# A change to a kernel

A Trainium2 kernel in Tile for eight cores. Each change is traced through the code before it is run; then its result is given, and at the end why.

## The inputs

From the reference program:

~~~python
kernel_name = 'mk_prb_d1_jaxref_r8_1b6516'
~~~

The reference program's inputs, by name, type and shape, before any split over the cores:

~~~text
L0_attn_hidden_states: bfloat16 [8, 256, 256]
L0_attn_W_in: bfloat16 [256, 8512]
L0_attn_conv_w: bfloat16 [4352, 4]
L0_attn_conv_b: bfloat16 [4352]
L0_attn_A: bfloat16 [64]
L0_attn_D: bfloat16 [64]
L0_attn_dt_bias: bfloat16 [64]
L0_attn_norm_w: bfloat16 [4096]
L0_attn_W_out: bfloat16 [4096, 256]
L0_ffn_W1: bfloat16 [6, 1024, 256]
L0_ffn_B1: bfloat16 [6, 1024]
L0_ffn_W2: bfloat16 [6, 256, 1024]
L0_ffn_B2: bfloat16 [6, 256]
L0_ffn_LN_G: bfloat16 [5, 256]
L0_ffn_LN_B: bfloat16 [5, 256]
~~~

## The kernel

This version passes the check below.

~~~python
import numpy as np
import ml_dtypes
import concourse.bass as bass
import concourse.tile as tile
from concourse import mybir
from concourse.replica_groups import PhysicalAddress, get_dma_mask_from_physical, logical_to_physical_core_id
BF = mybir.dt.bfloat16
F32 = mybir.dt.float32
AF = mybir.ActivationFunctionType
OP = mybir.AluOpType
GROUPS = [list(range(8))]
EPS = 1e-5
def input_shard_spec():
    c8 = ("core_a", "core_b", "hbm")
    return {
        "L0_attn_hidden_states": (c8, None, None),
        "L0_ffn_W1": (None, c8, None),
        "L0_ffn_W2": (None, None, c8),
    }
def _consts():
    p = np.arange(128)
    ident = np.eye(128, dtype=np.float32)
    mask = (p[:, None] <= p[None, :]).astype(np.float32)
    neg = np.where(p[:, None] < p[None, :], -1e30, 0.0).astype(np.float32)
    sel = np.zeros((128, 8), np.float32)
    for i in range(128):
        if i % 32 < 24:
            sel[i, i % 8] = -1.0
    return np.concatenate([ident, mask, sel, neg, np.tile(np.eye(32, dtype=np.float32), (4, 1))], axis=1).astype(ml_dtypes.bfloat16)
LAT = 0.12
def _patterns():
    hi = (np.arange(512) % 128 >= 64).astype(np.float32)
    c = np.ones((128, 512), np.float32)
    c[27::32] = -1e30 * hi
    lo = np.broadcast_to((np.arange(256) % 128 < 64).astype(np.float32), (64, 256))
    return c.astype(ml_dtypes.bfloat16), np.ascontiguousarray(lo).astype(ml_dtypes.bfloat16)
class Job:
    __slots__ = ("eng", "cost", "fn", "deps", "alloc", "free", "prio", "aset", "batch", "lat", "end", "start", "n")
    def __init__(self, eng, cost, fn, deps, alloc, free, prio, aset, batch, lat):
        self.eng, self.cost, self.fn, self.deps = eng, cost, fn, [d for d in deps if d is not None]
        self.alloc, self.free, self.prio, self.aset, self.batch, self.lat = alloc, free, prio, aset, batch, lat
        self.end = self.start = None
class Plan:
    def __init__(self, slots):
        self.jobs = []
        self.slots = {k: [0.0] * n for k, n in slots.items()}
        self.left = {}
    def job(self, eng, cost, fn, deps=(), alloc=(), free=(), prio=50, aset=None, batch=None, lat=LAT):
        j = Job(eng, cost, fn, deps, alloc, free, prio, aset, batch, lat)
        j.n = len(self.jobs)
        self.jobs.append(j)
        if batch is not None:
            self.left[batch] = self.left.get(batch, 0) + 1
        return j
    def run(self):
        t_eng = {}
        cur_set, lock, mode = None, None, None
        todo, outs, wait, rdy = [], {}, {}, {}
        for j in self.jobs:
            ds = set(j.deps)
            wait[j] = len(ds)
            for d in ds:
                outs.setdefault(d, []).append(j)
            if not ds:
                todo.append(j)
                rdy[j] = 0.0
        order = []
        while todo:
            best = {}
            for j in todo:
                est = max(t_eng.get(j.eng, 0.0), rdy[j])
                ok = True
                for p in j.alloc:
                    if not self.slots[p]:
                        ok = False
                        break
                    est = max(est, min(self.slots[p]))
                if not ok:
                    continue
                key = est
                if j.eng == "P" and j.aset != mode:
                    key = est + 0.1
                if j.eng == "A":
                    if lock is not None and j.batch != lock and j.aset is not None:
                        continue
                    if j.aset is not None and j.aset != cur_set and j.batch is None:
                        key = est + 1.5
                b = best.get(j.eng)
                now = t_eng.get(j.eng, 0.0)
                k = (max(key, now + 0.15), j.prio, j.n)
                if b is None or k < b[0]:
                    best[j.eng] = (k, est, j)
            assert best, [(j.n, j.eng) for j in todo][:20]
            k, est, j = min(best.values(), key=lambda v: (v[1], v[0]))
            cost = j.cost
            if j.eng == "A" and j.aset is not None and j.aset != cur_set:
                cost += 1.29
                cur_set = j.aset
            if j.eng == "P" and j.aset != mode:
                cost += 0.11
                mode = j.aset
            if j.batch is not None:
                self.left[j.batch] -= 1
                lock = j.batch if self.left[j.batch] else None
            for p in j.alloc:
                self.slots[p].remove(min(self.slots[p]))
            j.start = est
            j.end = est + cost
            t_eng[j.eng] = j.end
            for p in j.free:
                self.slots[p].append(j.end + j.lat)
            todo.remove(j)
            order.append(j)
            for o in outs.get(j, ()):
                wait[o] -= 1
                if not wait[o]:
                    rdy[o] = max([0.0] + [d.end + (d.lat if d.eng != o.eng else 0.02) for d in o.deps])
                    todo.append(o)
        self.finish = max(j.end for j in order)
        for j in order:
            if j.fn is not None:
                j.fn()
        return order
def bc(ap, shape):
    return ap.to_broadcast(shape)
def kernel(tc: tile.TileContext, ins: dict, outs: list) -> None:
    nc = tc.nc
    V, S, G, T = nc.vector, nc.scalar, nc.gpsimd, nc.tensor
    x_in = ins["L0_attn_hidden_states"]
    Wi = ins["L0_attn_W_in"]
    out = outs[0]
    csg_d, ilo_d = (nc.inline_tensor(a, name=n) for a, n in zip(_patterns(), ("csg_d", "ilo_d")))
    cst_d = nc.inline_tensor(_consts(), name="cst_d")
    from contextlib import ExitStack
    es = ExitStack()
    with es:
        P = es.enter_context(tc.tile_pool(name="persist", bufs=1))
        WP = es.enter_context(tc.tile_pool(name="wp", bufs=4))
        R2 = es.enter_context(tc.tile_pool(name="rot", bufs=2))
        H1 = es.enter_context(tc.tile_pool(name="hp", bufs=1))
        DG = es.enter_context(tc.tile_pool(name="dgp", bufs=4))
        U4P = es.enter_context(tc.tile_pool(name="u4p", bufs=2))
        WQ = es.enter_context(tc.tile_pool(name="wqp", bufs=1))
        R3 = es.enter_context(tc.tile_pool(name="rot3", bufs=3))
        DR = es.enter_context(tc.tile_pool(name="dr", bufs=1, space=bass.MemoryType.DRAM))
        BIG = es.enter_context(tc.tile_pool(name="big", bufs=2, space=bass.MemoryType.PSUM))
        MED = es.enter_context(tc.tile_pool(name="med", bufs=2, space=bass.MemoryType.PSUM))
        FF = es.enter_context(tc.tile_pool(name="ff", bufs=2, space=bass.MemoryType.PSUM))
        SSDP = lambda n: 60 + 2 * n
        U4G = (3, 4, 6, 5, 7)
        plan = Plan({"U4": 1, "WQ": 1, "d4": 1, "WP": 4, "BIG": 2, "MED": 2, "FF": 2, "u": 3, "E": 3, "g1": 3, "dg": 4, "M": 2, "h": 1})
        J = plan.job
        pe = lambda cols: cols * 0.52e-3
        def pt(shape, dt, name):
            return P.tile(shape, dt, name=name)
        x0 = pt([128, 2, 256], BF, "x0")
        cst = pt([128, 424], BF, "cst")
        ident = cst[:, 0:128]
        mask = cst[:, 128:256]
        sel = cst[:, 256:264]
        neg = cst[:, 264:392]
        st1 = pt([124, 128], BF, "st1")
        st2 = pt([34, 512], BF, "st2")
        st4 = pt([128, 128], BF, "st4")
        st5 = pt([8, 128], BF, "st5")
        w4 = pt([128, 136], BF, "w4")
        I4 = cst[:, 392:424]
        st3 = pt([10, 128], BF, "st3")
        Ah = pt([64, 1], BF, "Ah")
        dtb = pt([64, 1], BF, "dtb")
        Dbc = pt([128, 64], BF, "Dbc")
        b2 = pt([6, 256], BF, "b2")
        wst = U4P.tile([128, 4, 1040], BF, tag="U4", name="U4")[:].rearrange("p g x -> p (g x)")
        w1s = wst[:, 0:1536].rearrange("p (i d) -> p i d", i=6)
        w2s = wst[:, 1536:3072].rearrange("p (i a h) -> p i a h", i=6, a=2)
        w16 = pt([128, 2, 320], BF, "w16")
        wo = pt([128, 32, 256], BF, "wo")
        ones = pt([128, 1], BF, "ones")
        zt = pt([128, 512], BF, "zt")
        neghalf = pt([128, 1], F32, "neghalf")
        identf = pt([64, 64], F32, "identf")
        xn = pt([128, 2, 256], BF, "xn")
        xnT = pt([128, 2, 256], BF, "xnT")
        pc = pt([128, 134], F32, "pc")
        cw = pt([128, 34, 4], BF, "cw")
        Dc = pt([128, 32], F32, "Dc")
        mine = {}
        wff = [pt([128, 8, 2, 4, 128], BF, f"wff{i}") for i in range(3)]
        dtT = pt([64, 256], F32, "dtT")
        Af = pt([64, 1], F32, "Af")
        csg = pt([128, 2, 256], BF, "csg")
        mov = pt([128, 2, 8, 256], BF, "mov")
        dtt = pt([128, 2, 64], F32, "dtt")
        xT = pt([128, 34, 256], BF, "xT")
        dtx = pt([128, 2, 4096], BF, "dtx")
        cbm = pt([128, 3, 128], BF, "cbm")
        sz = pt([128, 32, 256], BF, "sz")
        fin0 = pt([128, 2, 256], F32, "fin0")
        fin = xn
        csd = DR.tile([8, 4, 8, 256], BF, name="csd")
        yg = sz
        sq = xT
        b1c = pc[:, 0:48]
        cbc = pc[:, 48:82]
        nwc = pc[:, 82:114]
        gc = pc[:, 114:124]
        lbc = pc[:, 124:134]
        SP = nc.sync
        DL = 1.6
        gate = [None]
        def dma(**kw):
            ins_ = SP.dma_start(**kw)
            if gate[0] is not None:
                tc.add_manual_dep(ins_.ins, gate[0].name, mybir.DependencyInfo(
                    mybir.DependencyClass.Sync, mybir.DependencyReason.DATA), reason="send first")
                gate[0] = None
        def load(kb, fn, deps=(), alloc=(), prio=50, eng="SP", n=1):
            return J(eng, max(kb / 330.0, 0.75 * n), fn, deps, alloc, (), prio, lat=DL)
        j_x = load(128, lambda: dma(out=x0[:], in_=x_in[0].rearrange("(a p) d -> p a d", p=128)), prio=0)
        j_cst = load(100, lambda: dma(out=cst[:], in_=cst_d[:, :]), prio=1)
        small = []
        def ld_small():
            q = nc.scalar
            q.dma_start(st2[:], ins["L0_attn_conv_w"][:, :].rearrange("(r p) k -> r (p k)", p=128))
            q.dma_start(st1[48:82, :], ins["L0_attn_conv_b"][:].rearrange("(r p) -> r p", p=128))
            q.dma_start(st1[0:48, :], ins["L0_ffn_B1"][:, :].rearrange("i (r p) -> (i r) p", p=128))
            q.dma_start(st1[82:114, :], ins["L0_attn_norm_w"][:].rearrange("(r p) -> r p", p=128))
            q.dma_start(st1[114:124, :], ins["L0_ffn_LN_G"][:, :].rearrange("i (r p) -> (i r) p", p=128))
            q.dma_start(st3[:], ins["L0_ffn_LN_B"][:, :].rearrange("i (r p) -> (i r) p", p=128))
            q.dma_start(dtb[:], ins["L0_attn_dt_bias"][:].rearrange("(p o) -> p o", o=1))
            q.dma_start(Ah[:], ins["L0_attn_A"][:].rearrange("(p o) -> p o", o=1))
        j_sm = J("A", 0.6, ld_small, prio=0, lat=6.2)
        def ld_w12(j):
            dma(out=w2s[:, 2 * j:2 * j + 2].rearrange("p i a h -> p (i a) h"),
                in_=ins["L0_ffn_W2"][2 * j:2 * j + 2].rearrange("i (a p) h -> p (i a) h", p=128))
            dma(out=w1s[:, 2 * j:2 * j + 2], in_=ins["L0_ffn_W1"][2 * j:2 * j + 2].rearrange("i h d -> h i d"))
        Wv = Wi[:, :].rearrange("(a p) c -> p a c", p=128)
        wc = {}
        def ld_w(c):
            if c == 16:
                t = w16
                n = 320
            else:
                t = WP.tile([128, 2, 512], BF, tag="w", name="w")
                n = 512
            dma(out=t[:], in_=Wv[:, :, c * 512:c * 512 + n])
            wc[c] = t
        j_w = {}
        j_w12 = {}
        chunks = []
        ORD = [0, 2, 1, 3, 4, 6, 5, 7]
        for g in ORD:
            chunks += [8 + g, g]
        def ldw(c, prio):
            j_w[c] = load(264 if c < 16 else 165, lambda: ld_w(c), alloc=["WP"] if c < 16 else [], prio=prio)
        ldw(16, 3)
        j_w12[0] = load(264, lambda: ld_w12(0), prio=2, n=2)
        for k in range(4):
            ldw(chunks[k], 4 + k)
        j_b2 = load(6, lambda: dma(out=b2[:], in_=ins["L0_ffn_B2"][:, :]), prio=9)
        def ld_w4():
            cv = ins["L0_attn_conv_w"][:, :].rearrange("(G c) k -> G (c k)", c=32)
            dma(out=st4[:], in_=cv[0:128])
            dma(out=st5[:], in_=cv[128:136])
        j_st4 = load(40, ld_w4, prio=10, n=2)
        j_w12[1] = load(264, lambda: ld_w12(1), prio=9, n=2)
        for k in range(4, 8):
            ldw(chunks[k], 6 + k)
        j_w12[2] = load(264, lambda: ld_w12(2), prio=15, n=2)
        for k in range(8, 16):
            ldw(chunks[k], 12 + k)
        j_D = load(32, lambda: dma(out=Dbc[:], in_=ins["L0_attn_D"][:].partition_broadcast(128)), prio=17)
        j_wo = []
        for k in range(4):
            def f(k=k):
                dma(out=wo[:, 8 * k:8 * k + 8, :], in_=
                             ins["L0_attn_W_out"][1024 * k:1024 * (k + 1), :].rearrange("(r p) d -> p r d", p=128))
            j_wo.append(load(524, f, prio=40 + k))
        def consts():
            V.memset(ones[:], 1.0)
            V.memset(neghalf[:], -0.5)
            V.memset(zt[:], 0.0)
        j_c0 = J("V", 0.25, consts, prio=0)
        def f_warm():
            wt = BIG.tile([128, 2, 512], F32, tag="big", name="warm")
            for k in range(10):
                T.matmul(wt[:, k % 2, :], zt[:, 0:128], zt[:], start=True, stop=True)
        J("P", 4.3, f_warm, [j_c0], ["BIG"], ["BIG"], prio=0)
        def f_csg():
            dma(out=csg[:], in_=csg_d[:, :].rearrange("p (r t) -> p r t", r=2))
            dma(out=csd[:, 3, :, :], in_=ilo_d[:, :].rearrange("(g e) t -> g e t", g=8))
        j_csg = J("SP", 1.6, f_csg, prio=16)
        j_c1 = J("V", 0.1, lambda: V.tensor_copy(identf[:], cst[0:64, 0:64]), [j_cst], prio=5)
        def ve_of(var_ap, tag, scale):
            ve = R3.tile([128, 1], F32, tag="ve" + tag, name="ve")
            V.tensor_scalar(ve[:], var_ap, scale, EPS, OP.mult, OP.add)
            return ve
        def pow_of(ve, tag):
            rs = R3.tile([128, 1], F32, tag="rs" + tag, name="rs")
            G.tensor_tensor(rs[:], ve[:], neghalf[:], OP.pow)
            return rs
        def layernorm_jobs(src, dst, deps, prio, free=(), src_fn=None):
            box = {}
            def f1():
                s = src()
                st = R3.tile([128, 6], F32, tag="bst", name="bst")
                V.bn_stats(st[:], s)
                ag = R3.tile([128, 2], F32, tag="bag", name="bag")
                V.bn_aggr(ag[:], st[:])
                box["ag"] = ag
                box["ve"] = ve_of(ag[:, 1:2], "l", 1.0)
            def f2():
                box["rs"] = pow_of(box["ve"], "l")
            def f3():
                V.tensor_scalar(dst(), src(), box["ag"][:, 0:1], box["rs"][:], OP.subtract, OP.mult)
            a = J("V", 0.73, f1, deps, prio=prio)
            b = J("G", 0.51, f2, [a], prio=prio)
            return J("V", 0.45, f3, [b], free=free, prio=prio)
        j_xnT = []
        for a in range(2):
            ln = layernorm_jobs(lambda a=a: x0[:, a, :], lambda a=a: xn[:, a, :], [j_x, j_c0], 1)
            box = {}
            def ft(a=a, box=box):
                tp = FF.tile([128, 2, 128], BF, tag="ff", name="tp")
                for d in range(2):
                    T.transpose(tp[:, d, :], xn[:, a, 128 * d:128 * d + 128], ident)
                box["tp"] = tp
            jt = J("P", 0.2, ft, [ln, j_cst], ["FF"], prio=1)
            j_xnT.append(J("V", 0.25, lambda a=a, box=box: V.tensor_copy(xnT[:, :, 128 * a:128 * a + 128], box["tp"][:]),
                           [jt], free=["FF"], prio=1))
        def vecs():
            vp = MED.tile([128, 512], BF, tag="med", name="vp")
            T.transpose(vp[:, 0:124], st1[:, :], ident[0:124, 0:124])
            T.transpose(vp[:, 124:134], st3[:, :], ident[0:10, 0:10])
            st2v = st2[:].rearrange("r (p k) -> r k p", k=4)
            for k in range(4):
                T.transpose(vp[:, 134 + 34 * k:168 + 34 * k], st2v[:, k, :], ident[0:34, 0:34])
            B["vp"] = vp
        B = {}
        j_vp = J("P", 0.4, vecs, [j_sm, j_cst], ["MED"], prio=2)
        def vecs2():
            vp = B["vp"]
            V.tensor_copy(cw[:].rearrange("p r k -> p k r"), vp[:, 134:270].rearrange("p (k r) -> p k r", k=4))
            V.tensor_copy(pc[:], vp[:, 0:134])
        j_pc = J("V", 0.45, vecs2, [j_vp], free=["MED"], prio=2)
        def dcs():
            Dv = Dbc[:].rearrange("p (c two) -> p two c", two=2)
            V.tensor_copy(Dc[0:64, :], Dv[0:64, 0, :])
            V.tensor_copy(Dc[64:128, :], Dv[64:128, 1, :])
        j_dc = J("V", 0.3, dcs, [j_sm, j_D], prio=60)
        cc = es.enter_context(tc.collective(replica_groups=GROUPS, shared_outs=[w[:] for w in wff], sems=3)) if False else None
        j_ff = []
        bcs = {}
        for j in range(3):
            last = None
            cps = []
            for l in range(2):
                box = {}
                def f1(j=j, l=l, box=box):
                    i = 2 * j + l
                    wp = MED.tile([128, 4, 128], BF, tag="med", name="wp")
                    for d in range(2):
                        T.transpose(wp[:, d, :], w1s[:, i, 128 * d:128 * d + 128], ident)
                        T.transpose(wp[:, 2 + d, :], w2s[:, i, d, :], ident)
                    box["wp"] = wp
                def f2(j=j, l=l, box=box):
                    if l == 0:
                        mine[j] = R2.tile([128, 2, 4, 128], BF, tag="mine", name="mine")
                    V.tensor_copy(mine[j][:, l], box["wp"][:])
                jt = J("P", 0.28, f1, [j_w12[j], j_cst], ["MED"], ["U4"] if (j, l) == (2, 1) else (), prio=3)
                cps.append(J("V", 0.35, f2, [jt], free=["MED"], prio=3))
            def ft(j=j):
                if j == 0:
                    B["cc_cm"] = tc.collective(replica_groups=GROUPS, shared_outs=[w[:] for w in wff], sems=3)
                    B["cc"] = B["cc_cm"].__enter__()
                c = B["cc"]
                inc = c.remote_dma_broadcast_einops(
                    wff[j][:].rearrange("p r l k h -> p r (l k h)"),
                    mine[j][:].rearrange("p l k h -> p (l k h)"),
                    remote_sem=c.sems[j], repeat="R p f -> S p R f")
                gate[0] = c.last_trigger.ins if hasattr(c.last_trigger, "ins") else c.last_trigger
                c.wait_inc(c.sems[j], inc, acquire=[wff[j][:]])
                if j == 2:
                    B["cc_cm"].__exit__(None, None, None)
            cuts = (3, 8, 12)
            jt = J("G", 0.2, ft, cps + [j_w[chunks[cuts[j] - 1]]], prio=0)
            j_ff.append(J("SP", 6.2, None, [jt], prio=0, lat=1.2))
            for c in chunks[cuts[j]:]:
                j_w[c].deps.append(j_ff[j])
            if j < 2:
                j_w12[j + 1].deps.append(j_ff[j])
            if j == 0:
                for jj in [j_b2, j_D, j_st4] + j_wo:
                    jj.deps.append(j_ff[0])
        def f_dt():
            dps = MED.tile([64, 256], F32, tag="med", name="dps")
            for a in range(2):
                T.matmul(dps[:], w16[:, a, 256:320], xnT[:, a, :], start=a == 0, stop=a == 1)
            B["dps"] = dps
        j_dt = J("P", pe(512), f_dt, j_xnT + [j_w[16]], ["MED"], prio=4)
        j_sp = J("A", 0.36, lambda: S.activation(dtT[:], B["dps"][:], AF.Softplus, bias=dtb[:]), [j_dt, j_sm],
                 free=["MED"], prio=1, aset="P")
        def f_cs():
            dA = R3.tile([64, 256], F32, tag="g1", name="dA")
            V.tensor_copy(Af[:], Ah[:])
            V.tensor_scalar(dA[:], dtT[:], Af[:], None, OP.mult)
            cs = R3.tile([64, 256], F32, tag="g1", name="cs")
            spl = R3.tile([64, 3, 256], BF, tag="E", name="spl")
            B["spl"] = spl
            V.tensor_tensor_scan(cs[:], bc(ones[0:64, 0:1], [64, 256]), dA[:], 0.0, OP.mult, OP.add)
            r1 = R3.tile([64, 256], F32, tag="g1", name="r1")
            r2 = R3.tile([64, 256], F32, tag="g1", name="r2")
            V.tensor_copy(spl[:, 0, :], cs[:])
            V.tensor_tensor(r1[:], cs[:], spl[:, 0, :], OP.subtract)
            V.tensor_copy(spl[:, 1, :], r1[:])
            V.tensor_tensor(r2[:], r1[:], spl[:, 1, :], OP.subtract)
            V.tensor_copy(spl[:, 2, :], r2[:])
        j_cs = J("V", 2.9, f_cs, [j_sp, j_sm], prio=20)
        def f_csd():
            cv = csd[:].rearrange("(q r) s e t -> q r s e t", r=2)
            for s in range(3):
                dma(out=csd[:, s, :, :], in_=B["spl"][:, s, :])
            for q in range(4):
                dma(out=mov[32 * q + 24:32 * q + 28, :, :, :].rearrange("p r e t -> p r (e t)"),
                    in_=cv[q].rearrange("r s e t -> s r (e t)"))
                dma(out=csg[32 * q:32 * q + 24, :, :], in_=cv[q, :, 0:3].rearrange("r s e t -> (s e) r t"))
        def f_mov(r):
            G.tensor_copy(mov[:, r], bc(sel.unsqueeze(2), [128, 8, 256]))
        j_mv = [J("G", 1.9, lambda r=r: f_mov(r), [j_cst, j_ff[0]] + j_xnT, prio=45) for r in range(2)]
        j_csd = J("SP", 8.2, f_csd, [j_cs, j_csg] + j_mv, prio=30, lat=2.0)
        def f_dtp():
            dtp = MED.tile([128, 2, 64], F32, tag="med", name="dtp")
            for c in range(2):
                T.transpose(dtp[:, c, :], dtT[:, 128 * c:128 * c + 128], identf[:])
            B["dtp"] = dtp
        j_dtp = J("P", 0.5, f_dtp, [j_sp, j_c1], ["MED"], prio=5)
        j_dtt = J("V", 0.25, lambda: V.tensor_copy(dtt[:], B["dtp"][:]), [j_dtp], free=["MED"], prio=5)
        cur = [xnT]
        cur_j = j_xnT
        j_fin0 = []
        FP = 10
        for i in range(6):
            box = {}
            w = wff[i // 2]
            l = i % 2
            gel = []
            for hp in range(4):
                def f1(i=i, hp=hp, box=box, w=w, l=l):
                    if hp == 0:
                        box["cur"] = cur[0]
                        box["h"] = H1.tile([128, 8, 256], BF, tag="h", name="h")
                    ph = FF.tile([128, 2, 256], F32, tag="ff", name="ph")
                    for e in range(2):
                        for d in range(2):
                            T.matmul(ph[:, e, :], w[:, 2 * hp + e, l, d, :], box["cur"][:, d, :], start=d == 0, stop=d == 1)
                    box[hp] = ph
                def f2(i=i, hp=hp, box=box):
                    for e in range(2):
                        rr = 2 * hp + e
                        S.activation(box["h"][:, rr, :], box[hp][:, e, :], AF.Gelu, bias=b1c[:, 8 * i + rr:8 * i + rr + 1])
                jm = J("P", pe(1024), f1, list(cur_j) + [j_ff[i // 2]], ["FF"] + (["h"] if hp == 0 else []), prio=FP)
                gel.append(J("A", 0.72, f2, [jm, j_pc], free=["FF"], prio=FP, aset="G", batch=i))
            nj = []
            for a in range(2):
                bx = {}
                def f3(i=i, a=a, box=box, bx=bx, w=w, l=l):
                    ts = slice(128 * a, 128 * a + 128)
                    if a == 0:
                        cur[0] = R2.tile([128, 2, 256], BF, tag="cur", name="cur") if i < 5 else None
                    box["nxt"] = cur[0]
                    po = FF.tile([128, 256], F32, tag="ff", name="po")
                    T.matmul(po[:], bc(ident[0:6, i:i + 1], [6, 128]), b2[:], start=True, stop=False)
                    for d in range(2):
                        T.matmul(po[:, 128 * d:128 * d + 128], box["cur"][:, d, ts], ident, start=False, stop=False,
                                 skip_group_check=True)
                    for rr in range(8):
                        T.matmul(po[:], box["h"][:, rr, ts], w[:, rr, l, 2:4, :].rearrange("p a b -> p (a b)"),
                                 start=False, stop=rr == 7)
                    bx["po"] = po
                jm = J("P", 1.5, f3, gel + [j_b2], ["FF"], ["h"] if a == 1 else (), prio=FP)
                if i < 5:
                    def fd(bx=bx):
                        if "xh" not in bx:
                            bx["xh"] = R2.tile([128, 256], BF, tag="xh", name="xh")
                        return bx["xh"][:]
                    ln = layernorm_jobs(lambda bx=bx: bx["po"][:], fd, [jm], FP, free=["FF"])
                    def f4(bx=bx):
                        tp = FF.tile([128, 2, 128], BF, tag="ff", name="tp")
                        for d in range(2):
                            T.transpose(tp[:, d, :], bx["xh"][:, 128 * d:128 * d + 128], ident)
                        bx["tp"] = tp
                    def f5(i=i, a=a, bx=bx, box=box):
                        ts = slice(128 * a, 128 * a + 128)
                        for d in range(2):
                            V.tensor_scalar(box["nxt"][:, d, ts], bx["tp"][:, d, :], gc[:, 2 * i + d:2 * i + d + 1],
                                            lbc[:, 2 * i + d:2 * i + d + 1], OP.mult, OP.add)
                    jt = J("P", pe(256), f4, [ln], ["FF"], prio=FP)
                    nj.append(J("V", 0.62, f5, [jt], free=["FF"], prio=FP))
                else:
                    def f6(a=a, bx=bx):
                        V.tensor_tensor(fin0[:, a, :], bx["po"][:], x0[:, a, :], OP.add)
                    j_fin0.append(J("V", 0.35, f6, [jm], free=["FF"], prio=FP))
            cur_j = nj
        def f_w4():
            wp4 = MED.tile([128, 136], BF, tag="med", name="wp4")
            T.transpose(wp4[:, 0:128], B["sp4"][:], ident)
            T.transpose(wp4[:, 128:136], B["sp5"][:], ident[0:8, 0:8])
            B["wp4"] = wp4
        def f_w4p():
            for nm, s, m in (("sp4", st4, 128), ("sp5", st5, 8)):
                B[nm] = P.tile([m, 128], BF, name=nm)
                V.tensor_copy(B[nm][:].rearrange("G (k c) -> G k c", k=4), s[:].rearrange("G (c k) -> G k c", k=4))
        j_w4b = J("V", 0.4, f_w4p, [j_st4], prio=25)
        j_w4a = J("P", 0.2, f_w4, [j_w4b, j_cst], ["MED"], prio=25)
        j_w4 = J("V", 0.2, lambda: V.tensor_copy(w4[:], B["wp4"][:]), [j_w4a], free=["MED"], prio=25)
        def wcol(col, a, n=128):
            c = col // 512
            return wc[c][:, a, col - 512 * c:col - 512 * c + n]
        def conv_group(cts, prio):
            n = len(cts)
            box = {}
            c = 8 + cts[0] // 4
            u4 = cts[0] < 32 and cts[0] // 4 in U4G
            def f1():
                up = BIG.tile([128, 4, 256], F32, tag="big", name="up")
                for e, ct in enumerate(cts):
                    for a in range(2):
                        lw = box["wq"][:, a, 128 * e:128 * e + 128] if u4 else wcol(4096 + 128 * ct, a)
                        T.matmul(up[:, e, :], lw, xnT[:, a, :], start=a == 0, stop=a == 1)
                box["up"] = up
            def f2():
                u = R3.tile([128, 4, 260], BF, tag="u", name="u")
                V.memset(u[:, :, 0:4], 0.0)
                V.tensor_copy(u[:, 0:n, 4:260], box["up"][:, 0:n, :])
                box["u"] = u
            j0 = j_w[c]
            if u4:
                def f0():
                    box["wq"] = WQ.tile([128, 2, 512], BF, tag="wq", name="wq")
                    G.tensor_copy(box["wq"][:].rearrange("p a (e c g) -> p (a e) c g", e=4, g=4),
                                  wc[c][:].rearrange("p a (e g c) -> p (a e) c g", e=4, g=4))
                j0 = J("G", 1.0, f0, [j_w[c]], ["WQ"], ["WP"], prio=prio)
            j1 = J("P", pe(512 * n), f1, j_xnT + [j0], ["BIG"], ["WQ"] if u4 else ["WP"] if c < 16 else (), prio=prio)
            j2 = J("V", 0.1 + 0.27 * n, f2, [j1], ["u"], ["BIG"], prio=prio)
            js, jms = [], []
            if u4:
                gi = cts[0] // 4
                def d1():
                    box["d4"] = WQ.tile([128, 16, 32], BF, tag="d4", name="d4")
                    G.tensor_tensor(box["d4"][:], bc(I4.unsqueeze(1), [128, 16, 32]),
                                    bc(w4[:, 16 * gi:16 * gi + 16].unsqueeze(2), [128, 16, 32]), OP.mult)
                jd = J("G", 1.05, d1, [j_w4], ["d4"], prio=prio)
                jx = []
                for k in range(4):
                    def d2(k=k):
                        if k == 0:
                            box["U"] = U4P.tile([128, 4, 1040], BF, tag="U4", name="U4")
                        dma(out=box["U"][32 * k:32 * k + 32, :, 0:1036],
                            in_=box["u"][:].rearrange("p e t -> p (e t)")[:, k + 1:k + 1037])
                    jx.append(J("SP", 0.82, d2, [j2] + jx[-1:], ["U4"] if k == 0 else (), ["u"] if k == 3 else (), prio=prio, lat=2.0))
                def d3():
                    cp = BIG.tile([128, 4, 256], F32, tag="big", name="cp")
                    for e in range(4):
                        for g in range(4):
                            T.matmul(cp[32 * g:32 * g + 32, e, :], box["d4"][:, 4 * e + g, :],
                                     box["U"][:, g, 260 * e:260 * e + 256], start=True, stop=True)
                    box["cp"] = cp
                jm = J("P", 0.56, d3, [jd] + jx, ["BIG"], ["U4", "d4"], prio=prio - 1, aset="C")
                for e, ct in enumerate(cts):
                    def d4(e=e, ct=ct):
                        S.activation(xT[:, ct, :], box["cp"][:, e, :], AF.Silu, bias=cbc[:, ct:ct + 1])
                    js.append(J("A", 0.36, d4, [jm, j_pc], free=["BIG"] if e == 3 else (), prio=prio, aset="S"))
            for e, ct in () if u4 else enumerate(cts):
                def f3(e=e, ct=ct):
                    dg = DG.tile([128, 4, 128], BF, tag="dg", name="dg")
                    G.tensor_tensor(dg[:], bc(ident.unsqueeze(1), [128, 4, 128]),
                                    bc(cw[:, ct, :].unsqueeze(2), [128, 4, 128]), OP.mult)
                    box["dg", e] = dg
                def f4(e=e, ct=ct):
                    if e == 0:
                        box["cp"] = BIG.tile([128, 4, 256], F32, tag="big", name="cp")
                    for k in range(4):
                        T.matmul(box["cp"][:, e, :], box["dg", e][:, k, :], box["u"][:, e, k + 1:k + 257],
                                 start=k == 0, stop=k == 3)
                def f5(e=e, ct=ct):
                    S.activation(xT[:, ct, :], box["cp"][:, e, :], AF.Silu, bias=cbc[:, ct:ct + 1])
                jd = J("G", 1.0, f3, [j_pc], ["dg"], prio=prio)
                last = e == n - 1
                jm = J("P", pe(1024), f4, [jd, j2] + jms[-1:], ["BIG"] if e == 0 else (), ["dg"] + (["u"] if last else []), prio=prio - 1)
                jms.append(jm)
                js.append(J("A", 0.36, f5, [jm], free=["BIG"] if last else (), prio=prio, aset="S"))
            if cts[0] >= 32:
                return js
            def f6():
                tp = MED.tile([128, 2, 512], BF, tag="med", name="xtp")
                for c_ in range(2):
                    for e, ct in enumerate(cts):
                        T.transpose(tp[:, c_, 128 * e:128 * e + 128], xT[:, ct, 128 * c_:128 * c_ + 128], ident)
                box["tp"] = tp
            def f7():
                c0 = cts[0]
                V.tensor_tensor(
                    dtx[:, :, 128 * c0:128 * c0 + 512].rearrange("p c (h q) -> p c h q", q=64),
                    box["tp"][:].rearrange("p c (h q) -> p c h q", q=64),
                    bc(dtt[:, :, 2 * c0:2 * c0 + 8].unsqueeze(3), [128, 2, 8, 64]), OP.mult)
            jt = J("P", pe(1024), f6, js, ["MED"], prio=prio - 1)
            return J("V", 1.15, f7, [jt, j_dtt], free=["MED"], prio=prio)
        def z_group(zg, prio):
            box = {}
            def f1():
                zp = BIG.tile([128, 4, 256], F32, tag="big", name="zp")
                for e in range(4):
                    for a in range(2):
                        T.matmul(zp[:, e, :], wcol(512 * zg + 128 * e, a), xnT[:, a, :], start=a == 0, stop=a == 1)
                box["zp"] = zp
            def f2():
                S.activation(sz[:, 4 * zg:4 * zg + 4, :], box["zp"][:], AF.Silu)
            j1 = J("P", pe(2048), f1, j_xnT + [j_w[zg]], ["BIG"], ["WP"], prio=prio)
            return J("A", 0.91, f2, [j1], free=["BIG"], prio=prio, aset="S")
        j_bc = conv_group([32, 33], 21)
        def f_cb():
            cbp = MED.tile([128, 3, 128], F32, tag="med", name="cbp")
            BT = xT[:, 32, :]
            CT = xT[:, 33, :]
            for b, (jc, ic) in enumerate([(0, 0), (1, 1), (0, 1)]):
                T.matmul(cbp[:, b, :], BT[:, 128 * jc:128 * jc + 128], CT[:, 128 * ic:128 * ic + 128], start=True, stop=True)
            B["cbp"] = cbp
        def f_cb2():
            cbp = B["cbp"]
            V.tensor_tensor(cbm[:, 0:2, :], cbp[:, 0:2, :], bc(mask.unsqueeze(1), [128, 2, 128]), OP.mult)
            V.tensor_copy(cbm[:, 2, :], cbp[:, 2, :])
        j_cb = J("P", pe(384), f_cb, j_bc, ["MED"], prio=30)
        j_cbm = J("V", 0.55, f_cb2, [j_cb], free=["MED"], prio=30)
        j_cv, j_z = {}, {}
        for k, g in enumerate(ORD):
            j_cv[g] = conv_group([4 * g + e for e in range(4)], 22 + 4 * k)
            j_z[g] = z_group(g, 23 + 4 * k)
        j_nw = []
        for k8 in range(4):
            def f(k8=k8):
                for k in range(8 * k8, 8 * k8 + 8):
                    V.tensor_scalar(wo[:, k, :], wo[:, k, :], nwc[:, k:k + 1], None, OP.mult)
            j_nw.append(J("V", 1.57, f, [j_wo[k8], j_pc], prio=70))
        j_o = []
        acc = {}
        def ssd_unit(r, qp, half, prio):
            Ms = {}
            mj = []
            qs = (2 * qp, 2 * qp + 1)
            for b, (jc, ic) in enumerate([(0, 0), (1, 1), (0, 1)]):
                box = {}
                def f1(b=b, jc=jc, ic=ic, box=box):
                    lp = BIG.tile([128, 2, 512], F32, tag="big", name="lp")
                    K = 28 if b < 2 else 27
                    for qi in range(2):
                        q = 2 * qp + qi
                        T.matmul(lp[:, qi, :], csg[32 * q:32 * q + K, r, 128 * jc:128 * jc + 128],
                                 mov[32 * q:32 * q + K, r, 4 * half:4 * half + 4, 128 * ic:128 * ic + 128],
                                 start=True, stop=b == 2)
                    if b < 2:
                        for qi in range(2):
                            ps = slice(64 * qi, 64 * qi + 64)
                            lv = lp[:, qi, :].rearrange("p (e i) -> p e i", e=4)
                            for jh in range(2):
                                T.matmul(lv[64 * jh:64 * jh + 64, :, 64 * jh:64 * jh + 64], neg[ps, 64 * qi:64 * qi + 64],
                                         bc(ident[ps, 64 * qi:64 * qi + 64].unsqueeze(1), [64, 4, 64]),
                                         start=False, stop=True)
                    box["lp"] = lp
                def f2(b=b, box=box):
                    E = R3.tile([128, 8, 128], BF, tag="E", name="E")
                    S.activation(E[:], box["lp"][:].rearrange("p q (e i) -> p (q e) i", e=4), AF.Exp)
                    box["E"] = E
                def f3(b=b, box=box):
                    M = R2.tile([128, 8, 128], BF, tag=f"M{b}", name="M")
                    V.tensor_tensor(M[:], box["E"][:], bc(cbm[:, b, :].unsqueeze(1), [128, 8, 128]), OP.mult)
                    Ms[b] = M
                j1 = J("P", (0.25 if b < 2 else 0) + 0.27, f1, [j_csd], ["BIG"], prio=prio - 1, aset="L")
                j2 = J("A", 0.91, f2, [j1], ["E"], ["BIG"], prio=prio, aset="E")
                mj.append(J("V", 0.6, f3, [j2, j_cbm], ["M"] if b == 0 else (), ["E"], prio=prio))
            for qi in range(2):
                c0 = 8 * qs[qi] + 4 * r + 2 * half
                box = {}
                def f4(qi=qi, c0=c0, box=box):
                    yp = MED.tile([128, 2, 256], F32, tag="med", name="yp")
                    for ci in range(2):
                        for (b, jc, ic, st, sp) in ((0, 0, 0, True, True), (2, 0, 1, True, False), (1, 1, 1, False, True)):
                            for hh in range(2):
                                hd = 2 * (c0 + ci) + hh
                                T.matmul(yp[64 * hh:64 * hh + 64, ci, 128 * ic:128 * ic + 128],
                                         dtx[:, jc, 64 * hd:64 * hd + 64],
                                         Ms[b][:, 4 * qi + 2 * ci + hh, :], start=st, stop=sp)
                    box["yp"] = yp
                def f5(c0=c0, box=box):
                    g1 = R3.tile([128, 2, 256], BF, tag="g1", name="g1")
                    for ci in range(2):
                        V.scalar_tensor_tensor(g1[:, ci, :], xT[:, c0 + ci, :], Dc[:, c0 + ci:c0 + ci + 1],
                                               box["yp"][:, ci, :], OP.mult, OP.add)
                    V.tensor_tensor(yg[:, c0:c0 + 2, :], g1[:], sz[:, c0:c0 + 2, :], OP.mult)
                def f6(c0=c0):
                    G.tensor_tensor(sq[:, c0:c0 + 2, :], yg[:, c0:c0 + 2, :], yg[:, c0:c0 + 2, :], OP.mult)
                def f7(c0=c0):
                    first = "op0" not in acc
                    if first:
                        for a in range(2):
                            t = FF.tile([128, 512], F32, tag="ff", name=f"op{a}")
                            acc[f"op{a}"] = t
                            T.matmul(t[:, 0:257], zt[:, 0:128], zt[:, 0:257], start=True, stop=False)
                    for k in (c0, c0 + 1):
                        for a in range(2):
                            ts = slice(128 * a, 128 * a + 128)
                            T.matmul(acc[f"op{a}"][:, 0:256], yg[:, k, ts], wo[:, k, :], start=False, stop=False,
                                     skip_group_check=True)
                def f8(c0=c0):
                    for k in (c0, c0 + 1):
                        for a in range(2):
                            T.matmul(acc[f"op{a}"][:, 256:257], sq[:, k, 128 * a:128 * a + 128], ones[:],
                                     start=False, stop=False, skip_group_check=True)
                g0 = c0 // 4
                j4 = J("P", pe(768), f4, mj + [j_cv[g0]], ["MED"], ["M"] if qi == 1 else (), prio=prio - 1, aset="Y")
                j5 = J("V", 1.25, f5, [j4, j_z[g0], j_dc], free=["MED"], prio=prio)
                j6 = J("G", 1.11, f6, [j5], prio=prio)
                j7 = J("P", pe(1024), f7, [j5, j_nw[c0 // 8]] + j_fin0 + j_o[:1], ["FF", "FF"] if not j_o else (), prio=prio + 20)
                j_o.append(j7)
                j_sq.append(J("P", 0.12, f8, [j6, j_o[0]], prio=prio + 21))
        j_sq = []
        n = 0
        for qp in range(2):
            for r in range(2):
                for half in range(2):
                    ssd_unit(r, qp, half, SSDP(n))
                    n += 1
        rs_ = {}
        def f_ss():
            for a in range(2):
                T.matmul(acc[f"op{a}"][:, 0:257], zt[:, 0:128], zt[:, 0:257], start=False, stop=True)
        j_ss = J("P", 0.3, f_ss, j_sq + j_o, prio=90)
        j_f = []
        for a in range(2):
            def f1(a=a):
                rs_["ve", a] = ve_of(acc[f"op{a}"][:, 256:257], "o", 1.0 / 4096)
            def f2(a=a):
                rs_[a] = pow_of(rs_["ve", a], "o")
            def f3(a=a):
                V.scalar_tensor_tensor(fin[:, a, :], acc[f"op{a}"][:, 0:256], rs_[a][:], fin0[:, a, :], OP.mult, OP.add)
            j1 = J("V", 0.07, f1, [j_ss])
            j2 = J("G", 0.5, f2, [j1])
            j_f.append(J("V", 0.4, f3, [j2] + j_o + j_fin0))
        every = wff[0][:].rearrange("p r l k h -> p (r l k h)")[:, 0:4096].rearrange("p (r f) -> p r f", r=8)
        def f_out():
            with tc.collective(replica_groups=GROUPS, shared_outs=[every], sems=1) as cc:
                (recv,) = cc.sems
                for arm in tc.SwitchCoreId([mybir.EngineType.Pool], n=128):
                    rank = arm.logical % 8
                    if rank == 0:
                        cc.wait_entry_barrier(synchronizes=[every])
                        G.tensor_copy(every[:, 0, :], fin[:].rearrange("p a d -> p (a d)"))
                        n = sum(get_dma_mask_from_physical(logical_to_physical_core_id(arm.logical + k), arm.pa.phys).bit_count()
                                for k in range(1, 8))
                        cc.wait_inc(recv, n, acquire=[every])
                    else:
                        dst = logical_to_physical_core_id(arm.logical - rank)
                        pa = PhysicalAddress.from_phys(dst, node_id=arm.node_id_4)
                        cc.remote_dma(every[:, rank, :], fin[:].rearrange("p a d -> p (a d)"), remote_sem=recv,
                                      pid=pa.pnc, routing_id=pa.rid,
                                      dma_engine_mask=get_dma_mask_from_physical(arm.pa.phys, dst))
        J("G", 5.0, f_out, j_f)
        ET = mybir.EngineType
        with tc.manual_schedule(engines={ET.PE, ET.Activation, ET.DVE, ET.SP, ET.Pool}):
            order = plan.run()
        nc.sync.dma_start(out.rearrange("r (a p) d -> p r a d", p=128),
                          every.rearrange("p r (a d) -> p r a d", a=2))
~~~

## The check

Each version is built for the chip and then run in the instruction-level simulator with its race detector on. The run must end, and the outputs must be finite and agree with the reference within bounds. A version can fail by a data race, a semaphore race, a deadlock, NaN or inf, wrong values, a read of memory that it has not written, or a refusal by the build. The simulator fills memory that was never written with NaN and refuses most reads of bytes that still belong to an earlier tile. Tile gives a tile its slot at its first write; tiles of one tag take their slots in the order in which the code first writes them, while other ready work may be reordered; a deadlock over slots is found when the kernel is built.

## Change 1, to the kernel above

~~~diff
--- before.py
+++ after.py
@@ -64,6 +64,15 @@
             if not ds:
                 todo.append(j)
                 rdy[j] = 0.0
+        bl = {}
+        import sys
+        sys.setrecursionlimit(10000)
+        def lev(j):
+            if j not in bl:
+                bl[j] = j.cost + max([0.0] + [lev(o) + (j.lat if o.eng != j.eng else 0.0) for o in outs.get(j, ())])
+            return bl[j]
+        for j in self.jobs:
+            lev(j)
         order = []
         while todo:
             best = {}
@@ -87,7 +96,7 @@
                         key = est + 1.5
                 b = best.get(j.eng)
                 now = t_eng.get(j.eng, 0.0)
-                k = (max(key, now + 0.15), j.prio, j.n)
+                k = (max(key, now + 0.15), (j.prio-0.5*bl[j]) if j.eng in "PVA" else j.prio, j.n)
                 if b is None or k < b[0]:
                     best[j.eng] = (k, est, j)
             assert best, [(j.n, j.eng) for j in todo][:20]
~~~

### Trace

1. The diff, hunk by hunk.
- Hunk 1, in `Plan.run`: adds a dictionary `bl`, a recursion limit, and `lev(j)`, the longest cost path from a job to the end. No tile, bank or semaphore.
- Hunk 2: the second element of the sort key changes from `j.prio` to `j.prio-0.5*bl[j]` for engines "P", "V", "A". "G" and "SP" keep `j.prio`. Emission order may move, hence the first-write order in tags big, med, ff, u, E, M0..M2.

2. Does the new Python run? `outs` is filled by the loop over all jobs before `lev` is called. Late additions such as `j_w[c].deps.append(j_ff[j])` precede `plan.run()`. The graph is acyclic, because the old planner emptied it. Recursion is as deep as one chain, within 10000. `j.eng in "PVA"` is a substring test: "SP" is not in "PVA", and "G" is not, so only the three intended engines match. The key stays a tuple of float, number, int. Closed.

3. Can a consumer be emitted before its producer? A job enters `todo` only when `wait[o]` is zero, whatever its key. So listed dependencies hold, and only unlisted ones matter. FFN `f2` reads `b1c` through `[jm, j_pc]`; `f5` reads `gc` and `lbc` after `gel`. `f4` of the SSD has `mj + [j_cv[g0]]`; `f5` has `[j4, j_z[g0], j_dc]`; `f7` has `j_nw[c0 // 8]`. The L matmuls have `j_csd`, which has `j_csg` and `j_mv`. Each read has its writer as an ancestor.

4. Which closures rely on sibling order? `f3` of the FFN sets `cur[0]` only when `a == 0`, and `f1` sets `box["h"]` only when `hp == 0`. Would a=1 overtake a=0? Both `jm` have the same deps, cost 1.5 and downstream costs (LN 0.73, G 0.51, 0.45, transpose, 0.62, then the same next-layer jobs), so `lev` gives the same float. The tie falls to `j.n`, and a=0 has the lower number. The four hp jobs are also symmetric: each `gel` feeds both `jm`. hp=0 additionally needs "h", freed by the preceding layer's a=1 job, before its layer norm, so it adds no delay. Closed by `j.n`.

5. `mine[j]` is allocated at `l == 0`. Both transposes cost 0.28, both copies 0.35, with the same successor `ft`; ties again go to l=0. Three `mine` tiles share two slots, but `j_w12[2]` depends on `j_ff[1]`, after the first send. `acc["op0"]` is created by the first `f7`; every later one has `j_o[:1]` and each `f8` has `j_o[0]`. Convolution `cp` is created at e=0, and `jms[-1:]` chains e=1..3.

6. Modelled slots: a job with `alloc` is eligible only if `self.slots[p]` is nonempty, so the releasing job is already in `order`. That precludes an inversion for BIG, MED, FF, u, E, dg, WQ, U4. Could the planner itself stick at `assert best`? It would if two `up` tiles waited for u while three u tiles waited for BIG. The G order that grants dg is still group order. A non-u4 `jm` of group k sits at 21+4k less half its path; `j1` of group k+1 is at 26+4k less a path about 2.6 longer, about 3.7 behind. u4 groups have a DMA chain of roughly 6 more, which narrows this by about 3 without an evident circular hold.

7. Unmodelled slots: "M" is charged only at `b == 0`, while M1 and M2 have two slots each. Could unit n+2 write M1 before unit n's `f4` on P? V would then wait for P, and P could wait for a MED tile that a later V `f5` frees. Units are spaced by 2 through `SSDP`. `f3` exceeds `f5` in path by 0.6+0.12+0.4+0.12 = 1.24, worth 0.62, so `f5` of n stays ahead of `f3` of n+1. On P, `f1` exceeds `f4` by about 2.4, worth 1.2, also under 2. The b=2 job is later than b=0 by only 0.125. Unit 0 is lifted by `j_o[0]`, in the safe direction. Order by unit is preserved among ready jobs. A late `j_cv` or `j_z` could still let a third unit pile up; the conv and z paths are longer, so the new key favours them further. Not excluded by hand.

8. Layer-norm temporaries have three slots and at most two live; `xh` and `cur` have two, and a layer ends before the next allocates. PSUM accesses stay under Tile's dependency tracking. The op accumulators start after all `j_fin0`, so both FF slots are free.

9. Forecast: the arithmetic and producers are unchanged, and sibling ties survive. The riskiest new access is an early M1 write; the spacing in `SSDP = lambda n: 60 + 2 * n` keeps unit order. A build-time slot deadlock is the remaining fault, ahead of any wrong value. A pass is expected.

Verdict before the run: it passes the check (chance of passing: 75 in 100).

### Result

The version passed the check.

## Why change 1 passed

A near version deadlocked:

~~~text
concourse.bass_interp.DeadlockException: Deadlock detected!
Tile M_1843 (needed by I-1844, InstTensorTensor from kernel.py::684) is waiting for a slot of tag 'M1' of pool 'rot' (bufs=2); all of that tag's slots are held by M_1752, M_1791.
Tile yp_1898 (needed by I-1899, InstMatmult from kernel.py::698) is waiting for a slot of tag 'med' of pool 'med' (bufs=2); all of that tag's slots are held by yp_1794, yp_1846.
If the tiles on a line above must be live at the same time, raise bufs= for their tag or give some of them another tag.
[cut]
~~~

From that version to this one:

~~~diff
--- before.py
+++ after.py
@@ -97,5 +97,5 @@
                 b = best.get(j.eng)
                 now = t_eng.get(j.eng, 0.0)
-                k = (max(key, now + 0.15), -bl[j] if j.eng in "VA" else j.prio, j.n)
+                k = (max(key, now + 0.15), (j.prio-0.5*bl[j]) if j.eng in "PVA" else j.prio, j.n)
                 if b is None or k < b[0]:
                     best[j.eng] = (k, est, j)
~~~

The weak place is tag `M1`. `Plan` charges "M" only at `b == 0`, so `M1` and `M2` have two real slots that nothing in the planner counts; the code shows this. A later unit's `f3` may thus be put on V before the `f4` that frees an older M1 tile is put on P.

The near version did that. It keyed V and A with `-bl[j]` alone, while P kept `j.prio`. An `f3` always has a longer path than an `f5` (by 1.24 in model time), so a ready `f3` of any unit beat a ready `f5`, and `SSDP` no longer counted on V. The message fits: I-1844, an `InstTensorTensor`, needs a third M1 slot; I-1899, a matmul into `yp_1898`, needs a med slot held by `yp_1794` and `yp_1846`. Likely the `f5` reads that release those sit behind I-1844 on V, and the `f4` that releases `M_1752` sits on P at or behind I-1899.

`(j.prio-0.5*bl[j]) if j.eng in "PVA"` puts the unit step of 2 back on V and A; P already had it through `j.prio` and keeps it beside the new path term. It exceeds the 0.62 by which `f3` is favoured over `f5`, and the 1.2 by which `f1` is favoured over `f4`. The key ranks only jobs within its 0.15 window, so this is a bias; the pass shows only that this schedule has no such deadlock.

On a chip. No chip run of this version is shown, and a pass in the simulator leaves that open.

The trace in hindsight. Step 7 decided it: it found the uncounted `M1`, described the very V and P cycle the near version hit, and gave the unit spacing as protection. It left the pile-up "Not excluded by hand"; the result settles that this schedule does not deadlock on it.

Step 6 has two wrong numbers. "a path about 2.6 longer" is 1.065+0.12+1.18+0.12 = 2.485 against the first `jm`, so the gap is about 3.76. The DMA chain of "roughly 6 more" is 4×0.82+2.0 = 5.28, which narrows the gap by 2.64. Neither alters its conclusion. Its "without an evident circular hold" was a guess; the passing build settles that the planner does not stick at `assert best`.

Step 7 also has two false statements that it did not need. "Unit 0 is lifted by `j_o[0]`" holds only for the first `f7` itself: behind every `f5` the path through `f6` and `f8`, 1.11+0.12+0.12 = 1.35, is longer than the 0.53+0.53 = 1.06 through the first `f7`, so the `f1` to `f5` jobs of unit 0 gain nothing. "the conv and z paths are longer" fails for z: up to `f5` the z path is about 2.2 from its P job and 1.03 from its A job, against at least 2.66 from `f1` and 2.27 from `f2`. What keeps z ahead is its priority, at most 51 against 59 and up.

The doubt about a slot deadlock in step 9 is also settled: the version has none.

To carry over. When a planner's priority key changes, list the tags whose slots it does not charge, such as M1 here, and check that every engine in the producer and consumer loop still ranks work units in the same order. Compare the unit spacing with the path-length bias between producer and releasing consumer.
